# Bidirectional selective-scan block with adaptive layer norm and gated feed-forward network

A Trainium2 kernel in raw Bass, and a series of changes to it. Each change is traced through the code, then its result is given.

The kernel runs a software pipeline over 16 batch elements: a "pre" body, a "first" body, a loop of "mid" bodies, a "last" body and a "tail". Each body has 128 units in eight passes of 16, and the scan itself goes unit by unit: PE and the Vector engine drive, the Vector engine scans, Pool multiplies by the C rows, and PE sums into `y_ps`. Beside the scan, tables of side steps (`PE_P`, `PE_Q`, `ACT_SIDE`, `DVE_SIDE`, `POOL_SIDE`) place the projections, norms, transposes and feed-forward work at fixed units, most of them sharing the PSUM banks `p_ps` and `q_ps`. The sync queue issues loads and stores at fixed units of the same numbering, with its waits standing in program order among them. Ordering between engines is by semaphores: `Signal.done` and `Signal.before` compute the targets of the side steps from the step tables, and helpers built on `of_body` compute those of the scan.

## The inputs

The reference program's inputs, by name, type and shape:

~~~text
L0_attn_x: float32 [16, 512, 256]
L0_attn_ln1_w: float32 [256]
L0_attn_ln1_b: float32 [256]
L0_attn_ln2_w: float32 [256]
L0_attn_ln2_b: float32 [256]
L0_attn_m1_W_in: float32 [1024, 256]
L0_attn_m1_conv_w: float32 [512, 4]
L0_attn_m1_conv_b: float32 [512]
L0_attn_m1_W_xp: float32 [144, 512]
L0_attn_m1_W_dt: float32 [512, 16]
L0_attn_m1_dt_b: float32 [512]
L0_attn_m1_A_log: float32 [512, 64]
L0_attn_m1_D: float32 [512]
L0_attn_m1_W_out: float32 [256, 512]
L0_attn_m2_W_in: float32 [1024, 256]
L0_attn_m2_conv_w: float32 [512, 4]
L0_attn_m2_conv_b: float32 [512]
L0_attn_m2_W_xp: float32 [144, 512]
L0_attn_m2_W_dt: float32 [512, 16]
L0_attn_m2_dt_b: float32 [512]
L0_attn_m2_A_log: float32 [512, 64]
L0_attn_m2_D: float32 [512]
L0_attn_m2_W_out: float32 [256, 512]
L0_ffn_w1_w: float32 [1024, 256]
L0_ffn_w1_s: float32 [1024]
L0_ffn_w2_w: float32 [1024, 256]
L0_ffn_w2_s: float32 [1024]
L0_ffn_h1_w: float32 [1024, 1024]
L0_ffn_h1_s: float32 [1024]
L0_ffn_h2_w: float32 [1024, 1024]
L0_ffn_h2_s: float32 [1024]
L0_ffn_w3_w: float32 [256, 1024]
L0_ffn_w3_s: float32 [256]
L0_c: float32 [16, 256]
L0_wmod: float32 [256, 1536]
~~~

## The kernel

This version passes the check below. Parts that the changes do not touch are left out, as marked.

~~~python
from contextlib import ExitStack
import concourse.bass as bass
from concourse import mybir
F32 = mybir.dt.float32
F32R = mybir.dt.float32r
ALU = mybir.AluOpType
ACT = mybir.ActivationFunctionType
P = 128
BATCH, T, D = 16, 512, 256
E = 2 * D
N = 64
RANK = D // 16
HID = 1024
TAPS = 4
EPS = 1e-5
EC = E // P
DC = D // P
HC = HID // P
TT = T // P
PAD = TAPS - 1
UNITS = 2 * N
HALVES = 2 * UNITS
NG, NN, EG = 16, 4, 32
JC = P // EG
PASSES = 2 * EC
DRIVE_RING, STATE_RING, ROW_RING, V_RING, V_AHEAD, POOL_AHEAD = 2, 4, 2, 2, 5, 3
PE_UNITS = tuple(range(1, UNITS, 2))
DVE_UNITS = tuple(range(0, UNITS, 2))
TH = T // 2
NO_CARRY = 1e34
SETUP = 24
KIND_PARTS = {
    "pre": ("next",),
    "first": ("o0", "p1", "next"),
    "mid": ("early", "o0", "late", "p1", "next"),
    "last": ("early", "o0", "late", "p1"),
    "tail": ("early", "late"),
}
SCAN_PARTS = ("first", "mid", "last")
P1_AT, X_AT, NEXT_AT, O0_AT = 10, 64, 78, 68
PASS_AT, FIRST_PASS_AT = (3, 5, 7, 9), (118, 119, 120, 121)
O1_AT, MIX_AT, N_AT, PRE_AT = 3, 15, 24, (5, 7, 14)
FFN_AT = (("early", 26, 38, 55, 72), ("late", 77, 89, 106, 123))
UT_AT = (121, 8, 24, 41, 57, 73, 78, 95)
GAPS = {"p1": 3, "next": 3}
def projection_steps(part, s):
    gap = GAPS[part]
    pe = [(s, part, "T0", 1), (s + 1, part, "T1", 1)]
    act = [(s, part, "T0", 1), (s + 1, part, "T1", 1)]
    dve = []
    for m in range(EC):
        x = s + 2 + gap * m
        pe.append((x, part, f"X{m}", 1))
        act.append((x, part, f"X{m}", 1))
        pe += [(x + 1 + i, part, f"K{m}", i) for i in range(2)]
        act.append((x + 2, part, f"K{m}", 1))
    s += 2 + gap * (EC - 1)
    act.append((s + 3, part, "xc", 1))
    pe += [(s + 4, part, "BC", 0), (s + 5, part, "BC", 1)]
    act.append((s + 5, part, "BC", 1))
    dve.append((s + 6, part, "BC", 1))
    pe += [(s + 7, part, "CL", 0), (s + 8, part, "CL", 1)]
    act.append((s + 8, part, "CL", 2))
    pe += [(s + 9, part, "BT", 0), (s + 10, part, "BT", 1)]
    act.append((s + 10, part, "BT", 1))
    for m in range(EC):
        pe.append((s + 11 + m, part, f"D{m}", 1))
        act.append((s + 11 + m, part, f"D{m}", 2))
    act += [(s + 15, part, "exp", 1), (s + 15, part, "one", 1)]
    dve.append((s + 17, part, "rest", 1))
    act.append((s + 18, part, "ln", 1))
    pool = [(s + 18 + i, part, name, 1) for i, name in enumerate(("ra", "rb", "la", "lb", "ua", "ub"))]
    dve.append((s + 24, part, "cut", 1))
    for m in range(EC):
        pe.append((s + 24 + m, part, f"Z{m}", 1))
        act.append((s + 24 + m, part, f"Z{m}", 1))
    act.append((s + 28, part, "sz", 1))
    return pe, act, dve, pool
def norm_steps(part, name, s):
    dve = [(s, part, name + "_stats", TT), (s + 1, part, name + "_aggr", TT)]
    scaled = [(s + 4, part, "x_scale", 1), (s + 5, part, "x_shift", 1)] if name == "x" else []
    return [(s + 2, part, name + "_rstd", 9)] + scaled, [(s + 3, part, name + "_norm", TT)], dve
def side_steps():
    pe_p, act, dve, pe_q, pool = [], [], [], [], []
    for c in range(EC):
        dve.append((NG * (c + 1), "o0", f"Y0{c}", 1))
        dve.append((NG * (EC + c + 1), "o0", f"Y1{c}", 1) if c < EC - 1 else (0, "early", f"Y1{c}", 1))
    for i, name in enumerate(("O1a", "O1b")):
        pe_q += [(O1_AT + 2 * i, "early", name, 0), (O1_AT + 1 + 2 * i, "early", name, 1)]
        dve.append((O1_AT + 2 + 2 * i, "early", name, 1))
    pool += [(at, "early", f"pre{i}", 1) for i, at in enumerate(PRE_AT)]
    pool.append((MIX_AT, "early", "mix", 1))
    pool.append((MIX_AT + 1, "early", "mixed", 1))
    for k in range(DC):
        pe_q.append((N_AT + k, "early", f"N{k}", 1))
        act.append((N_AT + k, "early", f"N{k}", 1))
    for i, (part, f_at, h_at, g_at, w_at) in enumerate(FFN_AT):
        for m in range(HC):
            pe_q.append((f_at + m, part, f"F{i}{m}", 1))
            act.append((f_at + m, part, f"F{i}{m}", 2))
        act.append((f_at + HC, part, f"silu{i}", 1))
        pool += [(f_at + HC + 1 + j, part, f"glu{i}{j}", 1) for j in range(2)]
        for kind, s in (("H", h_at), ("G", g_at)):
            for m in range(HC):
                pe_q += [(s + 2 * m + j, part, f"{kind}{i}{m}", j) for j in range(2)]
                act.append((s + 2 * m + 1, part, f"{kind}{i}{m}", 1))
            act.append((s + 2 * HC, part, f"gelu{i}{kind}", 1))
        pe_q += [(w_at + j, part, f"W{i}", j // 3) for j in range(4)]
        dve.append((w_at + 4, part, f"W{i}", 1))
        pool.append((w_at + 4, part, f"add{i}", 1))
    for nth in range(PASSES):
        pe_p.append((UT_AT[nth], "o0" if nth else "next", f"UT{nth}", 1))
        act.append((UT_AT[nth], "o0" if nth else "next", f"UT{nth}", 1))
    for i, name in enumerate(("O0a", "O0b")):
        pe_p += [(O0_AT + 2 * i, "o0", name, 0), (O0_AT + 1 + 2 * i, "o0", name, 1)]
        act.append((O0_AT + 1 + 2 * i, "o0", name, 1))
    for part, name, s in (("early", "o", MIX_AT - 7), ("early", "n", MIX_AT + 3), ("next", "x", X_AT), ("next", "h", X_AT + 7)):
        a, b, c = norm_steps(part, name, s)
        pool += a
        act += b
        dve += c
    for part, s in (("p1", P1_AT), ("next", NEXT_AT)):
        a, b, c, d = projection_steps(part, s)
        pe_p += a
        act += b
        dve += c
        pool += d
    in_order = lambda steps: sorted(steps, key=lambda x: x[0])
    from_q = {x[1:3] for x in pe_q}
    act.sort(key=lambda x: x[1:3] not in from_q)
    return in_order(pe_p), in_order(pe_q), in_order(act), in_order(dve), in_order(pool)
PE_P, PE_Q, ACT_SIDE, DVE_SIDE, POOL_SIDE = side_steps()
CROWDED = tuple(u for u in DVE_UNITS if sum(x[0] in (u, u + 1) for x in PE_P + PE_Q) > 2)
# ... lines 134 to 141 left out
CHUNKS = chunks()
class At:
    def __init__(self, b, kind):
        self.b, self.kind = b, kind
    def has(self, part):
        return part in KIND_PARTS[self.kind]
class Signal:
    def __init__(self, sem, steps, by=1):
        self.sem, self.by = sem, by
        self.steps = steps
        self.total = {k: sum(n for _, part, _, n in steps if part in parts) for k, parts in KIND_PARTS.items()}
# ... lines 153 to 160 left out
    def done(self, at, part, name, k=None):
        count = 0
        for _, p, n, ops in self.steps:
            if p not in KIND_PARTS[at.kind]:
                continue
            if (p, n) == (part, name) and ops:
                return self.before(at) + self.by * (count + (ops if k is None else k + 1))
            count += ops
        raise KeyError((part, name))
def adaln_kernel(nc, x, win, wxp, wdt, wout, f1, h1, h2, w3, cols, rows, c_t, wmod, consts, spread_rows, out):
    ctx = ExitStack()
    with ctx:
        def sb(name, shape, dt=F32):
            return ctx.enter_context(nc.sbuf_tensor(name, shape, dt))
        def sem(name):
            return ctx.enter_context(nc.semaphore(name))
        skip_dram = nc.dram_tensor("skip_diag", (2, P, EC * P), F32, kind="Internal").ap()
        conv_dram = nc.dram_tensor("conv_taps", (2, P, EC * TAPS * P), F32, kind="Internal").ap()
        mod_dram = nc.dram_tensor("mod_rows", (BATCH, 6, D), F32, kind="Internal").ap()
        modc_dram = nc.dram_tensor("mod_cols", (BATCH, P, 2 * DC), F32, kind="Internal").ap()
        xn_dram = nc.dram_tensor("xn_rows", (BATCH, T, D), F32, kind="Internal").ap()
        ud_dram = nc.dram_tensor("ud_rows", (2, E, 2, T), F32, kind="Internal").ap()
        bc_dram = nc.dram_tensor("bc_rows", (2, N, T), F32, kind="Internal").ap()
# ... lines 184 to 250 left out
        driven = ctx.enter_context(nc.psum_tensor("driven", [P, DRIVE_RING, 2, T], F32))
        y_ps = ctx.enter_context(nc.psum_tensor("y_ps", [P, T], F32))
        b_ps = ctx.enter_context(nc.psum_tensor("b_ps", [P, T], F32))
        p_ps = ctx.enter_context(nc.psum_tensor("p_ps", [P, T], F32))
        q_ps = ctx.enter_context(nc.psum_tensor("q_ps", [P, T], F32))
# ... lines 256 to 284 left out
        def chunk_slot(at, part, name):
            if at.kind == "first":
                return 0
            if at.kind == "tail" and part == "late":
                return 1 - mid_slot[part, name]
            return mid_slot[part, name]
        class ChunkSignal:
            def __init__(self):
                self.sems = [sem("wq_in0"), sem("wq_in1")]
            def counts(self, kind):
                at = At(None, kind)
                n = [0, 0]
                for _, part, name, _ in CHUNKS:
                    if at.has(part):
                        n[chunk_slot(at, part, name)] += 1
                return n
# ... lines 301 to 314 left out
        def of_body(at, per_body, index):
            return at.b * per_body + index
        def last_user(k, ring, count):
            if k >= ring:
                return k - ring
            return max(r for r in range(count) if r % ring == k) - count
        def read_done(at, unit):
            return of_body(at, HALVES, 2 * unit + 2) + 2 * ROW_RING
        def slot_free(at, unit):
            return of_body(at, UNITS, unit - STATE_RING + 1) + STATE_RING
        def c_loaded(at, unit):
            return of_body(at, 16 * UNITS // ROW_RING, 16 * (unit // ROW_RING + 1))
        def pass_loaded(at, nth):
            return of_body(at, 64 * (PASSES // 2), 64 * (nth // 2 + 1))
        def pe_drives(at, unit, h):
            return of_body(at, 2 * len(PE_UNITS), 2 * (unit // 2) + h + 1) + 2 * V_RING
        def v_free(at, unit):
            return of_body(at, 2 * len(PE_UNITS), 2 * (unit // 2 - V_RING + 1)) + 2 * V_RING
        def v_count(at, unit):
            return of_body(at, len(PE_UNITS), len([u for u in PE_UNITS if u <= unit]))
        def dve_drives(at, unit, h):
            return of_body(at, 2 * len(DVE_UNITS), 2 * (unit // 2) + h + 1) + 1
        def u_rows(unit):
            return ud_rep[:, unit % UNITS // NG % 2, :, 0, :]
        def chunk_view(at, part, name):
            w = wq_sb[:, chunk_slot(at, part, name), :]
            if name[0] in "Ow":
                return w.rearrange("p (k n) -> p k n", k=4)
            if name[0] == "f":
                return w.rearrange("p (m w k n) -> p m w k n", m=2, w=2, k=DC)
            return w.rearrange("p (k n) -> p k n", k=HC)
        def bodies(eng, body):
            body(At(-1, "pre"))
            body(At(0, "first"))
            with eng.Fori(1, BATCH - 1) as b:
                body(At(b, "mid"))
            body(At(BATCH - 1, "last"))
            body(At(BATCH, "tail"))
        def last_unit(at):
            return UNITS if at.kind in SCAN_PARTS else 128
        def q_bank(at, part, name):
            if at.kind != "tail":
                return q_ps
            return (q_ps, p_ps)[[s[1:3] for s in PE_Q if at.has(s[1]) and s[3]].index((part, name)) % 2]
        block = ctx.enter_context(nc.Block())
        @block.sync
        def _(sp):
# ... lines 362 to 379 left out
            def wait(s, value):
                sp.wait_ge(s, value)
                sp.sem_inc(passed, 1)
            def rows_of(t, b):
                return t[bass.ds(b, 1)].rearrange("a (tt p) d -> p (a tt) d", p=P)
# ... lines 385 to 394 left out
            def load_wout(at):
                wait(pe_p.sem, pe_p.done(at, "p1", "Z3"))
                sp.dma_start(wp_sb[:].rearrange("p a k n -> p (a k n)"), wout[0]).then_inc(wp_in.sem, 16)
            def load_wdt(at, part):
                d = 1 if part == "p1" else 0
                wait(act_side.sem, act_side.done(at, part, "X3"))
                sp.dma_start(wdt_sb[d], wdt[:, d, :]).then_inc(wdt_in.sem, 16)
            def load_conv(at, part):
                if at.kind != "pre":
                    wait(ud_out.sem, ud_out.before(at) if part == "p1" else ud_out.done(at, "p1", "ud"))
                d = 1 if part == "p1" else 0
                sp.dma_start(dt_sb[:].rearrange("p c t -> p (c t)"), conv_dram[d]).then_inc(conv_in.sem, 16)
            def load_skip(at, part):
                d = 1 if part == "o0" else 0
                if at.kind != "pre":
                    wait(summed, of_body(at, UNITS, NG * (EC - 1 if d else PASSES - 1) + 1) + STATE_RING)
                sp.dma_start(skip_w[:].rearrange("p c n -> p (c n)"), skip_dram[d]).then_inc(skip_in.sem, 16)
            def load_wxp(at, part):
                d = 1 if part == "p1" else 0
                if at.kind != "pre":
                    if d == 0:
                        wait(dve_side.sem, dve_side.done(at, "o0", f"Y0{EC - 1}"))
                    elif at.kind != "first":
                        wait(dve_side.sem, dve_side.done(at, "early", f"Y1{EC - 1}"))
                sp.dma_start(wxp_sb[d], wxp[:, d]).then_inc(wxp_in.sem, 16)
            def load_chunk(at, i):
# ... lines 421 to 441 left out
            def load_u(at, nth):
                if nth % EC == 0:
                    wait(ud_out.sem, ud_out.done(at, "p1" if nth else "next", "ud"))
                if at.kind != "pre":
                    wait(pe_p.sem, pe_p.done(at, "o0", f"UT{(nth - 1) % PASSES}") if nth != 1 else pe_p.before(at))
                sp.dma_start(u_nat[:], ud_dram[nth // EC, nth % EC * P:(nth % EC + 1) * P, 0, :]).then_inc(u_in.sem, 16)
            def store_bc(at, part):
                if at.kind != "pre":
                    wait(was_read, read_done(at, UNITS // 2 - 1 if part == "next" else -1))
                wait(act_side.sem, act_side.done(at, part, "CL"))
                sp.dma_start(bc_dram[1 if part == "p1" else 0], c_sb).then_inc(bc_out.sem, 16)
            def store_ud(at, part, m):
                d = 1 if part == "p1" else 0
                if m == 0:
                    if at.kind != "pre":
                        wait(scanned, of_body(at, HALVES, 0 if d else 2 * N) + DRIVE_RING)
                    wait(dve_side.sem, dve_side.done(at, part, "cut"))
                to = ud_dram[d, m * P:(m + 1) * P]
                sp.dma_start(to[:, 0, :], u_sb[:, m, :]).then_inc(ud_out.sem, 16)
                sp.dma_start(to[:, 1, :], dt_sb[:, m, :]).then_inc(ud_out.sem, 16)
            def load_pass(at, nth, j):
                if j == 0:
                    if at.kind != "pre":
                        wait(scanned, of_body(at, HALVES, 2 * NG * (nth - 1)) + DRIVE_RING)
                    if nth % EC == 0:
                        wait(ud_out.sem, ud_out.done(at, "p1" if nth == EC else "next", "ud"))
                d, c = nth // EC % 2, nth % EC
                rows = ud_dram[d, c * P + EG * j:c * P + EG * (j + 1)].rearrange("e s t -> e (s t)")
                sp.dma_start(ud_rep[:, nth % 2, j].rearrange("p s t -> p (s t)"),
                             rows.unsqueeze(1).to_broadcast([EG, NN, 2 * T])).then_inc(ud_in[nth % 2], 16)
            def load_next(at):
                if at.kind != "pre":
                    wait(pe_p.sem, pe_p.done(at, "p1", "T1"))
                    wait(xn_out.sem, xn_out.before(at))
                    wait(dve_side.sem, dve_side.before(at))
                nxt = at.b + 1
                sp.dma_start(xa[:], rows_of(x, nxt)).then_inc(x_in.sem, 16)
                sp.dma_start(mod_p[:], mod_dram[bass.ds(nxt, 1), 0:2, :].rearrange("a s d -> (a s) d")
                             .partition_broadcast(P)).then_inc(modp_in.sem, 16)
            def store_xn(at):
                wait(act_side.sem, act_side.done(at, "next", "h_norm"))
                sp.dma_start(rows_of(xn_dram, at.b + 1), xa[:]).then_inc(xn_out.sem, 16)
            def load_previous(at):
                wait(out_stored.sem, out_stored.before(at) + 16)
                wait(xn_out.sem, xn_out.before(at))
                prev = at.b - 1
                sp.dma_start(xn_q[:], rows_of(xn_dram, prev)).then_inc(q_in.sem, 16)
                sp.dma_start(x_q[:], rows_of(x, prev)).then_inc(q_in.sem, 16)
                sp.dma_start(mod_q[:], mod_dram[bass.ds(prev, 1), 2:6, :].rearrange("a s d -> (a s) d")
                             .partition_broadcast(P)).then_inc(q_in.sem, 16)
                sp.dma_start(mod_c[:], modc_dram[bass.ds(prev, 1)].rearrange("a p s -> (a p) s")).then_inc(q_in.sem, 16)
            def store_out(at):
                wait(pool_side.sem, pool_side.done(at, "late", "add1"))
                sp.dma_start(rows_of(out, at.b - 1), x_q[:]).then_inc(out_stored.sem, 16)
            def body(at):
                for unit in range(UNITS):
# ... lines 498 to 504 left out
                    if unit + 3 in UT_AT and at.has("o0" if UT_AT.index(unit + 3) else "next"):
                        load_u(at, UT_AT.index(unit + 3))
                    if unit % NG in PASS_AT and unit < UNITS - NG and at.kind in SCAN_PARTS:
                        load_pass(at, unit // NG + 1, PASS_AT.index(unit % NG))
                    if unit == P1_AT + 11 + 3 * GAPS["p1"] and at.has("p1"):
                        store_bc(at, "p1")
                    if 0 <= unit - P1_AT - 3 * GAPS["p1"] - 27 < EC and at.has("p1"):
                        store_ud(at, "p1", unit - P1_AT - 3 * GAPS["p1"] - 27)
                    if unit == NEXT_AT + 11 + 3 * GAPS["next"] and at.has("next"):
                        store_bc(at, "next")
                    if 0 <= unit - NEXT_AT - 3 * GAPS["next"] - 27 < EC and at.has("next"):
                        store_ud(at, "next", unit - NEXT_AT - 3 * GAPS["next"] - 27)
                    if unit in FIRST_PASS_AT and at.has("next"):
                        load_pass(at, PASSES, FIRST_PASS_AT.index(unit))
                    if unit == max(P1_AT - 5, 0) and at.has("p1"):
                        load_wp(at, "p1", 0)
                    if unit == P1_AT + 3 + 3 * GAPS["p1"] and at.has("p1"):
                        load_wp(at, "p1", 1)
# ... lines 523 to 526 left out
                    if unit == NEXT_AT - 4 and at.has("next"):
                        load_conv(at, "next")
                    if unit == P1_AT and at.has("p1"):
                        load_wxp(at, "p1")
                    if unit == NEXT_AT and at.has("next"):
                        load_wxp(at, "next")
                    if unit == P1_AT + 30 + 3 * GAPS["p1"] and at.has("o0"):
                        load_wout(at)
                    if unit == X_AT - 8 and at.has("next"):
                        load_next(at)
                    if unit == NG * (EC - 1) + 4 and at.has("o0"):
                        load_skip(at, "o0")
                    if unit == NG * (PASSES - 1) + 4 and at.has("next"):
# ... lines 540 to 554 left out
        def _(pe):
# ... lines 556 to 572 left out
            def bank_free(at, stream, part, name):
# ... lines 574 to 581 left out
                elif at.kind not in ("pre", "first"):
                    pe.wait_ge(act_side.sem, act_side.before(at))
                    pe.wait_ge(dve_side.sem, dve_side.before(at))
                elif at.kind == "first":
                    pe.wait_ge(act_side.sem, act_side.before(at))
            def project(at, part, name, quarter):
# ... lines 588 to 634 left out
                elif name[0] == "O":
                    half = "ab".index(name[2])
                    if half == 0 and quarter == 0:
                        pe.wait_ge(dve_side.sem, dve_side.done(at, part, f"Y0{EC - 1}"))
                        pe.wait_ge(wp_in.sem, wp_in.done(at, part, "wout"))
                    w = wp_sb[:].rearrange("p a k n -> p (a k n)").rearrange("p (k n) -> p k n", k=EC)
# ... lines 641 to 712 left out
            def side(at, unit):
                for steps, signal, emit in ((PE_Q, pe_q, network), (PE_P, pe_p, project)):
                    for s, part, name, n in steps:
                        if s != unit or not at.has(part):
                            continue
                        first = min(x[0] for x in steps if x[1:3] == (part, name))
                        mm = emit(at, part, name, s - first)
                        if n:
                            mm.then_inc(signal.sem, 1)
# ... lines 722 to 744 left out
            def accumulate(at, unit):
                k = unit % UNITS
                nth, g = k // NG, k % NG
                if g == 0:
# ... lines 749 to 753 left out
                    if c == 0:
# ... lines 755 to 757 left out
                        else:
                            pe.wait_ge(pool_side.sem, pool_side.before(at))
                    pe.matmul(y_ps[:], skip_w[:, c, :], xc_sb[d][:, c, :], start=True, stop=False)
                pe.wait_ge(was_read, read_done(at, unit))
# ... lines 762 to 791 left out
        def _(act):
# ... lines 793 to 804 left out
            def side(at, unit):
                for s, part, name, _ in ACT_SIDE:
                    if s == unit and at.has(part):
                        step(at, part, name)
            def step(at, part, name):
                done = act_side.sem
                def after_pe(signal):
                    act.wait_ge(signal.sem, signal.done(at, part, name))
                if name.endswith("norm"):
                    i = 0 if part == "next" else 1
                    src, dst = {"o": (o_sb, o_sb), "n": (x_q, o_sb), "x": (xa, xa), "h": (xa, xa)}[name[0]]
                    act.wait_ge(pool_side.sem, pool_side.done(at, part, name[0] + "_rstd"))
                    for tt in range(TT):
                        act.activation(dst[:, tt, :], src[:, tt, :], ACT.Identity, scale=rstd[:, i, tt:tt + 1],
                                       bias=less_mean[:, i, tt:tt + 1]).then_inc(done, 1)
                elif part in ("p1", "next"):
                    d = 1 if part == "p1" else 0
                    kind, m = name[0], (int(name[1]) if name[1:].isdigit() else 0)
                    if kind == "T":
                        after_pe(pe_p)
                        act.activation(x_t[:, m, :], p_ps[:], ACT.Identity, scale=ln1[:, 0, m:m + 1], bias=ln1[:, 1, m:m + 1]).then_inc(done, 1)
                    elif kind == "X":
                        after_pe(pe_p)
                        if m == 0 and at.kind != "pre":
                            act.wait_ge(ud_out.sem, ud_out.before(at) if d else ud_out.done(at, "p1", "ud"))
                            if d == 0:
                                act.wait_ge(pe_p.sem, pe_p.done(at, "o0", "O0b"))
                            elif at.kind != "first":
                                act.wait_ge(pe_q.sem, pe_q.done(at, "early", "O1b"))
                        act.activation(u_sb[:, m, :], p_ps[:], ACT.Copy).then_inc(done, 1)
                    elif kind == "K":
                        after_pe(pe_p)
                        act.activation(xc_sb[d][:, m, :], p_ps[:], ACT.Identity, bias=conv_b[:, d, m:m + 1]).then_inc(done, 1)
                    elif name == "xc":
                        act.wait_ge(done, act_side.done(at, part, "K3"))
                        act.activation(xc_sb[d][:], xc_sb[d][:], ACT.Silu).then_inc(done, 1)
                    elif name == "BC":
                        after_pe(pe_p)
# ... lines 843 to 857 left out
                    elif kind == "D":
                        after_pe(pe_p)
                        if m == 0:
                            act.wait_ge(bc_out.sem, bc_out.done(at, part, "bc"))
                        act.activation(dt_sb[:, m, :], p_ps[:], ACT.Relu, bias=dt_b[:, d, m:m + 1]).then_inc(done, 1)
                        act.activation(u_sb[:, m, :], p_ps[:], ACT.Abs, bias=dt_b[:, d, m:m + 1]).then_inc(done, 1)
                    elif name == "exp":
                        act.wait_ge(done, act_side.done(at, part, "D3"))
                        act.activation(u_sb, u_sb, ACT.Exp, scale=-1.0).then_inc(done, 1)
                    elif name == "one":
                        act.wait_ge(done, act_side.done(at, part, "exp"))
                        act.activation(sz_sb[d][:], u_sb, ACT.Identity, bias=one).then_inc(done, 1)
                    elif name == "ln":
                        act.wait_ge(dve_side.sem, dve_side.done(at, part, "rest", 0))
                        act.activation(sz_sb[d][:], sz_sb[d][:], ACT.Ln).then_inc(done, 1)
                    elif kind == "Z":
                        after_pe(pe_p)
                        if m == 0:
                            act.wait_ge(pool_side.sem, pool_side.done(at, part, "lb"))
                        act.activation(sz_sb[d][:, m, :], p_ps[:], ACT.Copy).then_inc(done, 1)
                    else:
                        act.wait_ge(done, act_side.done(at, part, "Z3"))
                        act.activation(sz_sb[d][:], sz_sb[d][:], ACT.Silu).then_inc(done, 1)
                elif name[0] == "U":
                    after_pe(pe_p)
# ... lines 883 to 891 left out
                elif name[0] == "F":
                    after_pe(pe_q)
                    m = int(name[2])
                    if m == 0 and (name[1] == "1" or at.kind != "first"):
                        act.wait_ge(pool_side.sem, pool_side.done(at, "early", "add0") if name[1] == "1"
                                    else pool_side.before(at))
                    for which, hid in enumerate((hid1, hid2)):
                        act.activation(hid[:, m, :], q_bank(at, part, name)[:, which * TH:(which + 1) * TH], ACT.Identity,
                                       scale=scales[:, which, m:m + 1]).then_inc(done, 1)
                elif name.startswith("silu"):
                    act.wait_ge(done, act_side.done(at, part, f"F{name[4]}{HC - 1}"))
                    act.activation(hid1[:], hid1[:], ACT.Silu).then_inc(done, 1)
                elif name[0] in "HG":
                    after_pe(pe_q)
                    m, s = int(name[2]), 2 if name[0] == "H" else 3
                    if name[0] == "H" and m == 0:
                        act.wait_ge(pool_side.sem, pool_side.done(at, part, f"glu{name[1]}1"))
                    act.activation((hid2 if s == 2 else hid1)[:, m, :], q_bank(at, part, name)[:, 0:TH], ACT.Identity,
                                   scale=scales[:, s, m:m + 1]).then_inc(done, 1)
                elif name.startswith("gelu"):
                    act.wait_ge(done, act_side.done(at, part, f"{name[5]}{name[4]}{HC - 1}"))
                    hid = hid2 if name[5] == "H" else hid1
                    act.activation(hid[:], hid[:], ACT.Gelu).then_inc(done, 1)
                else:
                    after_pe(pe_p)
                    i = "ab".index(name[2])
                    if i == 0 and at.kind != "first":
                        act.wait_ge(pe_q.sem, pe_q.done(at, "early", "N1"))
                    act.activation(o_sb[:, 2 * i:2 * i + 2, :], p_ps[:].rearrange("p (a n) -> p a n", a=2),
                                   ACT.Copy).then_inc(done, 1)
# ... lines 922 to 932 left out
            def make_v(at, unit, part):
                nth, g = unit % UNITS // NG, unit % NG
                if part == 0:
                    act.wait_ge(pe_driven, v_free(at, unit))
                    if g == 1:
                        act.wait_ge(act_side.sem, act_side.done(at, "o0" if nth else "next", f"UT{nth}")
                                    if nth or unit >= UNITS else act_side.before(at))
                for tt in (2,) if part else (0, 1):
# ... lines 941 to 946 left out
            def in_scan(at, unit):
                return at.kind in SCAN_PARTS if unit < UNITS else at.has("next")
# ... lines 949 to 965 left out
        def _(dve):
            made = [0]
            def setup(ins):
                made[0] += 1
                ins.then_inc(setup_dve, 1)
                dve.wait_ge(setup_dve, made[0])
# ... lines 972 to 1004 left out
            def side(at, unit):
                for s, part, name, n in DVE_SIDE:
                    if s == unit and at.has(part):
                        step(at, part, name, n)
            at_unit = {f"Y{nth // EC}{nth % EC}": NG * (nth + 1) % UNITS for nth in range(PASSES)}
            def step(at, part, name, n_ops):
                k = [0]
                def emit(ins, settle=False):
                    ins.then_inc(dve_side.sem, 1)
                    k[0] += 1
                    if settle:
                        dve.wait_ge(dve_side.sem, dve_side.done(at, part, name, k[0] - 1))
                def own(earlier):
                    dve.wait_ge(dve_side.sem, dve_side.done(at, part, earlier))
                if name[0] == "Y":
                    d, c = int(name[1]), int(name[2])
                    dve.wait_ge(summed, of_body(at, UNITS, at_unit[name]) + STATE_RING)
                    if c == 0:
                        dve.wait_ge(act_side.sem, act_side.done(at, "p1", "sz") if d else act_side.before(at))
                    dst = xc_sb[0][:, c, :] if d == 0 else xc_sb[1][:, c, ::-1]
                    emit(dve.tensor_tensor(dst, y_ps[:], sz_sb[d][:, c, :], ALU.mult))
# ... lines 1026 to 1030 left out
                elif name[1:2] == "_":
# ... lines 1032 to 1034 left out
                    if name[2:] == "stats":
                        if kind == "x":
                            dve.wait_ge(x_in.sem, x_in.done(at, "next", "x"))
                        if kind == "n":
                            dve.wait_ge(pool_side.sem, pool_side.done(at, "early", "mixed"))
                        if kind == "o":
                            own("O1b")
                        if kind == "h":
                            dve.wait_ge(pool_side.sem, pool_side.done(at, part, "x_shift"))
                        for tt in range(TT):
                            emit(dve.bn_stats(stats[:, i, tt, :], src[:, tt, :]))
                    elif name[2:] == "aggr":
                        own(kind + "_stats")
                        dve.sem_inc(passed, 1)
                        for tt in range(TT):
                            emit(dve.bn_aggr(mv[:, i, tt, :], stats[:, i, tt, :]))
                elif name in ("W0", "W1"):
                    i = int(name[1])
                    dve.wait_ge(pe_q.sem, pe_q.done(at, part, name))
                    tmp = hid2[:, 0:2, :]
                    emit(dve.tensor_tensor(tmp, q_bank(at, part, name)[:].rearrange("p (a n) -> p a n", a=2),
                                           mod_q[:, 3, :].unsqueeze(1).to_broadcast([P, 2, D]), ALU.mult))
                else:
                    d = 1 if part == "p1" else 0
                    if name == "BC":
                        dve.wait_ge(act_side.sem, act_side.done(at, part, name))
                        emit(dve.scalar_tensor_tensor(b_parts[d][:], p_ps[:], lower, b_parts[d][:].bitcast(F32),
                                                      ALU.mult, ALU.subtract))
                    elif name == "rest":
                        dve.wait_ge(act_side.sem, act_side.done(at, part, "one"))
                        emit(dve.scalar_tensor_tensor(u_sb, sz_sb[d][:], 1.0, u_sb, ALU.subtract, ALU.subtract))
                    else:
                        dve.wait_ge(pool_side.sem, pool_side.done(at, part, "ub"))
                        emit(dve.memset(dt_sb[:, :, 0:1], NO_CARRY))
                assert k[0] == n_ops, (name, k[0], n_ops)
            def drive(at, unit, h):
                nth = unit % UNITS // NG
# ... lines 1072 to 1076 left out
                dve.tensor_tensor(driven[:, h], u_rows(unit)[:, 2 * h:2 * h + 2],
                                  b_ps[:].unsqueeze(1).to_broadcast([P, 2, T]), ALU.mult).then_inc(dve_driven, 1)
            def scan(at, q):
                unit, h = q // 2, q % 2
# ... lines 1081 to 1086 left out
                dve.tensor_tensor_scan(flat, flat, driven[:, q % DRIVE_RING].rearrange("p j t -> p (j t)"), 0.0,
                                       ALU.mult, ALU.add).then_inc(scanned, 1)
            def body(at):
                scans = at.kind in SCAN_PARTS
# ... lines 1091 to 1103 left out
        def _(pool):
            pool.sem_inc(was_read, 2 * ROW_RING)
            def read(at, q):
# ... lines 1107 to 1111 left out
                pool.tensor_tensor(part, part, c_rep[:, unit % ROW_RING, :].unsqueeze(1).to_broadcast([P, 2, T]),
                                   ALU.mult).then_inc(was_read, 1)
            def step(at, part, name):
                done = pool_side.sem
                if name.endswith("rstd"):
                    i, k = (0 if part == "next" else 1), [0]
                    def emit(ins):
                        ins.then_inc(done, 1)
                        k[0] += 1
                        if k[0] < 9:
                            pool.wait_ge(done, pool_side.done(at, part, name, k[0] - 1))
                    pool.wait_ge(dve_side.sem, dve_side.done(at, part, name[0] + "_aggr"))
                    mean, v, r, nb = mv[:, i, :, 0], mv[:, i, :, 1], rstd[:, i, :], less_mean[:, i, :]
                    t, ve = newton[:, i, :], stats[:, i, :, 1]
# ... lines 1126 to 1128 left out
                    emit(pool.tensor_tensor(t, t, ve, ALU.mult))
                    emit(pool.tensor_tensor(t, three.to_broadcast([P, TT]), t, ALU.subtract))
                    emit(pool.tensor_tensor(r, r, half.to_broadcast([P, TT]), ALU.mult))
                    emit(pool.tensor_tensor(r, r, t, ALU.mult))
                    emit(pool.tensor_tensor(nb, mean, r, ALU.mult))
                    emit(pool.tensor_tensor(nb, zero.to_broadcast([P, TT]), nb, ALU.subtract))
                def over_tiles(row):
                    return row.unsqueeze(1).to_broadcast([P, TT, D])
                if name == "x_scale":
                    pool.wait_ge(modp_in.sem, modp_in.done(at, "next", "modp"))
                    pool.wait_ge(act_side.sem, act_side.done(at, part, "x_norm"))
                    pool.tensor_tensor(xa[:], xa[:], over_tiles(mod_p[:, 1, :]), ALU.mult).then_inc(done, 1)
                if name == "x_shift":
                    pool.wait_ge(done, pool_side.done(at, part, "x_scale"))
                    pool.tensor_tensor(xa[:], xa[:], over_tiles(mod_p[:, 0, :]), ALU.add).then_inc(done, 1)
                if name == "mix":
                    pool.wait_ge(q_in.sem, q_in.done(at, "early", "q"))
                    pool.wait_ge(act_side.sem, act_side.done(at, "early", "o_norm"))
                    pool.tensor_tensor(o_sb[:], o_sb[:], over_tiles(mod_q[:, 0, :]), ALU.mult).then_inc(done, 1)
                if name.startswith("pre"):
                    if name == "pre0":
                        pool.wait_ge(q_in.sem, q_in.done(at, "early", "q"))
                        pool.tensor_tensor(xn_q[:], xn_q[:], over_tiles(mod_q[:, 1, :]), ALU.mult).then_inc(done, 1)
                    elif name == "pre1":
                        pool.tensor_tensor(x_q[:], x_q[:], over_tiles(mod_q[:, 2, :]), ALU.add).then_inc(done, 1)
                    else:
                        pool.wait_ge(done, pool_side.done(at, part, "pre1"))
                        pool.tensor_tensor(x_q[:], x_q[:], xn_q[:], ALU.add).then_inc(done, 1)
                if name.startswith("add"):
                    i = int(name[3])
                    pool.wait_ge(dve_side.sem, dve_side.done(at, part, f"W{i}"))
                    dst = x_q[:, 2 * i:2 * i + 2, :]
                    pool.tensor_tensor(dst, dst, hid2[:, 0:2, :], ALU.add).then_inc(done, 1)
                if name == "mixed":
                    pool.wait_ge(done, pool_side.done(at, part, "pre2"))
                    pool.wait_ge(done, pool_side.done(at, part, "mix"))
                    pool.tensor_tensor(x_q[:], x_q[:], o_sb[:], ALU.add).then_inc(done, 1)
                if name.startswith("glu"):
                    pool.wait_ge(act_side.sem, act_side.done(at, part, f"silu{name[3]}"))
                    h = slice(4 * int(name[4]), 4 * int(name[4]) + 4)
                    pool.tensor_tensor(hid1[:, h, :], hid1[:, h, :], hid2[:, h, :], ALU.mult).then_inc(done, 1)
                if part in ("p1", "next") and name[0] in "rlu" and name[1:] in ("a", "b"):
                    d, c = (1 if part == "p1" else 0), (slice(0, 2) if name[1] == "a" else slice(2, EC))
                    if name == "ra":
                        pool.wait_ge(dve_side.sem, dve_side.done(at, part, "rest"))
                    if name == "la":
                        pool.wait_ge(act_side.sem, act_side.done(at, part, "ln"))
                    if name[0] == "l":
                        pool.wait_ge(done, pool_side.done(at, part, "r" + name[1]))
                    if name[0] == "u":
                        pool.wait_ge(done, pool_side.done(at, part, "l" + name[1]))
                    if name[0] == "r":
                        pool.tensor_tensor(dt_sb[:, c], dt_sb[:, c], u_sb[:, c], ALU.subtract).then_inc(done, 1)
                    elif name[0] == "l":
                        pool.tensor_tensor(dt_sb[:, c], dt_sb[:, c], sz_sb[d][:, c], ALU.add).then_inc(done, 1)
                    else:
                        pool.tensor_tensor(u_sb[:, c], dt_sb[:, c], xc_sb[d][:, c], ALU.mult).then_inc(done, 1)
            def side(at, unit):
                for s, part, name, _ in POOL_SIDE:
                    if s == unit and at.has(part):
                        step(at, part, name)
            def make_v(at, unit):
                nth, g = unit % UNITS // NG, unit % NG
                pool.wait_ge(pe_driven, v_free(at, unit))
                if g == 1:
                    pool.wait_ge(act_side.sem, act_side.done(at, "o0" if nth else "next", f"UT{nth}"))
                pool.tensor_tensor(v_sb[:, unit // 2 % V_RING, TT - 1].rearrange("p j e n -> p (j e) n"),
                                   u_t[:, nth % 2, TT - 1, :].unsqueeze(2).to_broadcast([P, P, NN]),
                                   b_t[:, nth // EC, TT - 1, NN * g:NN * (g + 1)].unsqueeze(1).to_broadcast([P, P, NN]),
                                   ALU.mult).then_inc(v_pooled, 1)
            def body(at):
                for unit in range(UNITS):
# ... lines 1201 to 1208 left out
_ORDER = ["x", "win", "wxp", "wdt", "wout", "f1", "h1", "h2", "w3", "cols", "rows", "c_t", "wmod", "consts", "spread_rows"]
def kernel(**inputs):
# ... lines 1211 to 1219 left out
    proj = np.concatenate([RANK + np.tile(np.arange(N).reshape(NN, 1, -1), (1, 2, 1)).reshape(-1),
# ... lines 1221 to 1223 left out
    arrays = {
# ... lines 1225 to 1242 left out
        "spread_rows": (np.where(np.arange(P) % EG >= EG // 2, 1, -1)[:, None] * np.tile(np.tile(np.eye(EG // 2).reshape(-1, NN, 1, NN), (1, 1, EG, 1)).reshape(EG // 2, -1), (2 * NN, 1))).astype(np.float32),
# ... lines 1244 to 1246 left out
    for name in _ORDER:
        a = np.ascontiguousarray(arrays[name])
        data[f"in_{name}"] = a
        args.append(nc.dram_tensor(f"in_{name}", a.shape, mybir.dt.from_np(a.dtype), kind="ExternalInput").ap())
    out = nc.dram_tensor("out", (BATCH, T, D), F32, kind="ExternalOutput").ap()
# ... lines 1252 to 1255 left out
~~~

## The check

Each version is built for the chip and then run in the instruction-level simulator with its race detector on. The run must end, and the outputs must be finite and agree with the reference within bounds. A version can fail by a data race (a PSUM bank conflict among them), a semaphore race, a deadlock, NaN or inf, wrong values, a read of memory that it has not written, or a refusal by the build. The simulator fills memory that was never written with NaN and refuses most reads of bytes that still belong to an earlier tile.

## Change 1, to the kernel above

~~~diff
--- before.py
+++ after.py
@@ -78,8 +78,9 @@
     return pe, act, dve, pool
 def norm_steps(part, name, s):
     dve = [(s, part, name + "_stats", TT), (s + 1, part, name + "_aggr", TT)]
-    scaled = [(s + 4, part, "x_scale", 1), (s + 5, part, "x_shift", 1)] if name == "x" else []
-    return [(s + 2, part, name + "_rstd", 9)] + scaled, [(s + 3, part, name + "_norm", TT)], dve
+    if name == "x":
+        dve += [(s + 4, part, "x_scale", 1), (s + 5, part, "x_shift", 1)]
+    return [(s + 2, part, name + "_rstd", 9)], [(s + 3, part, name + "_norm", TT)], dve
 def side_steps():
     pe_p, act, dve, pe_q, pool = [], [], [], [], []
     for c in range(EC):
@@ -89,7 +90,7 @@
         pe_q += [(O1_AT + 2 * i, "early", name, 0), (O1_AT + 1 + 2 * i, "early", name, 1)]
         dve.append((O1_AT + 2 + 2 * i, "early", name, 1))
     pool += [(at, "early", f"pre{i}", 1) for i, at in enumerate(PRE_AT)]
-    pool.append((MIX_AT, "early", "mix", 1))
+    dve.append((MIX_AT, "early", "mix", 1))
     pool.append((MIX_AT + 1, "early", "mixed", 1))
     for k in range(DC):
         pe_q.append((N_AT + k, "early", f"N{k}", 1))
@@ -530,7 +531,7 @@
                         load_wxp(at, "p1")
                     if unit == NEXT_AT and at.has("next"):
                         load_wxp(at, "next")
-                    if unit == P1_AT + 30 + 3 * GAPS["p1"] and at.has("o0"):
+                    if unit == P1_AT + 28 + 3 * GAPS["p1"] and at.has("o0"):
                         load_wout(at)
                     if unit == X_AT - 8 and at.has("next"):
                         load_next(at)
@@ -1016,6 +1017,8 @@
                         dve.wait_ge(dve_side.sem, dve_side.done(at, part, name, k[0] - 1))
                 def own(earlier):
                     dve.wait_ge(dve_side.sem, dve_side.done(at, part, earlier))
+                def over_tiles(row):
+                    return row.unsqueeze(1).to_broadcast([P, TT, D])
                 if name[0] == "Y":
                     d, c = int(name[1]), int(name[2])
                     dve.wait_ge(summed, of_body(at, UNITS, at_unit[name]) + STATE_RING)
@@ -1040,7 +1043,7 @@
                         if kind == "o":
                             own("O1b")
                         if kind == "h":
-                            dve.wait_ge(pool_side.sem, pool_side.done(at, part, "x_shift"))
+                            own("x_shift")
                         for tt in range(TT):
                             emit(dve.bn_stats(stats[:, i, tt, :], src[:, tt, :]))
                     elif name[2:] == "aggr":
@@ -1048,6 +1051,17 @@
                         dve.sem_inc(passed, 1)
                         for tt in range(TT):
                             emit(dve.bn_aggr(mv[:, i, tt, :], stats[:, i, tt, :]))
+                    elif name[2:] == "scale":
+                        dve.wait_ge(modp_in.sem, modp_in.done(at, "next", "modp"))
+                        dve.wait_ge(act_side.sem, act_side.done(at, part, "x_norm"))
+                        emit(dve.tensor_tensor(xa[:], xa[:], over_tiles(mod_p[:, 1, :]), ALU.mult))
+                    else:
+                        own("x_scale")
+                        emit(dve.tensor_tensor(xa[:], xa[:], over_tiles(mod_p[:, 0, :]), ALU.add))
+                elif name == "mix":
+                    dve.wait_ge(q_in.sem, q_in.done(at, "early", "q"))
+                    dve.wait_ge(act_side.sem, act_side.done(at, "early", "o_norm"))
+                    emit(dve.tensor_tensor(o_sb[:], o_sb[:], over_tiles(mod_q[:, 0, :]), ALU.mult))
                 elif name in ("W0", "W1"):
                     i = int(name[1])
                     dve.wait_ge(pe_q.sem, pe_q.done(at, part, name))
@@ -1132,20 +1146,9 @@
                     emit(pool.tensor_tensor(r, r, t, ALU.mult))
                     emit(pool.tensor_tensor(nb, mean, r, ALU.mult))
                     emit(pool.tensor_tensor(nb, zero.to_broadcast([P, TT]), nb, ALU.subtract))
-                def over_tiles(row):
-                    return row.unsqueeze(1).to_broadcast([P, TT, D])
-                if name == "x_scale":
-                    pool.wait_ge(modp_in.sem, modp_in.done(at, "next", "modp"))
-                    pool.wait_ge(act_side.sem, act_side.done(at, part, "x_norm"))
-                    pool.tensor_tensor(xa[:], xa[:], over_tiles(mod_p[:, 1, :]), ALU.mult).then_inc(done, 1)
-                if name == "x_shift":
-                    pool.wait_ge(done, pool_side.done(at, part, "x_scale"))
-                    pool.tensor_tensor(xa[:], xa[:], over_tiles(mod_p[:, 0, :]), ALU.add).then_inc(done, 1)
-                if name == "mix":
-                    pool.wait_ge(q_in.sem, q_in.done(at, "early", "q"))
-                    pool.wait_ge(act_side.sem, act_side.done(at, "early", "o_norm"))
-                    pool.tensor_tensor(o_sb[:], o_sb[:], over_tiles(mod_q[:, 0, :]), ALU.mult).then_inc(done, 1)
                 if name.startswith("pre"):
+                    def over_tiles(row):
+                        return row.unsqueeze(1).to_broadcast([P, TT, D])
                     if name == "pre0":
                         pool.wait_ge(q_in.sem, q_in.done(at, "early", "q"))
                         pool.tensor_tensor(xn_q[:], xn_q[:], over_tiles(mod_q[:, 1, :]), ALU.mult).then_inc(done, 1)
@@ -1161,7 +1164,7 @@
                     pool.tensor_tensor(dst, dst, hid2[:, 0:2, :], ALU.add).then_inc(done, 1)
                 if name == "mixed":
                     pool.wait_ge(done, pool_side.done(at, part, "pre2"))
-                    pool.wait_ge(done, pool_side.done(at, part, "mix"))
+                    pool.wait_ge(dve_side.sem, dve_side.done(at, part, "mix"))
                     pool.tensor_tensor(x_q[:], x_q[:], o_sb[:], ALU.add).then_inc(done, 1)
                 if name.startswith("glu"):
                     pool.wait_ge(act_side.sem, act_side.done(at, part, f"silu{name[3]}"))
~~~

The `x_scale`, `x_shift` and `mix` steps move from the Pool engine to the Vector engine, with their waits, and `load_wout` is issued two units earlier. Two things are to be checked: whether every access to `xa` and `o_sb` around the moved steps is ordered through `dve_side`, and whether `Z3` can complete without any DMA that the sync queue issues after `load_wout`.

`x_norm` on ACT writes `xa`; `x_scale` at unit 68 waits for it on `act_side` and for `mod_p` on `modp_in`. `x_shift` calls `own("x_scale")`, `h_stats` calls `own("x_shift")`, and `h_norm`, the next writer, waits for `h_rstd`, which waits for `h_aggr`. `mix` waits for `q_in` and `o_norm`. `mixed` waits on `dve_side` for `mix`, `n_stats` waits for `mixed`, and `n_norm` rewrites `o_sb` only after `n_rstd`. Every hand-over of `xa` and `o_sb` has a count behind it.

`load_wout` stands at unit 47, and PE emits `Z3` at unit 48. Behind it come `store_ud` for m = 2 and 3 (units 48, 49) and `load_pass` of pass 4 from unit 51. The drain of `Z0` waits for `lb`, a chain back through `ln`, `rest` and `D3` to `bc_out`, raised by `store_bc` at unit 30. The second `load_wp` is at unit 22, and pass 3, which unit 48 opens, loads at units 35 to 41. These all precede `load_wout`, and no load printed behind it feeds PE by unit 48, so its wait is met.

Verdict: it passes the check.

Result: the version passed the check.

## Change 2, on top of change 1

~~~diff
--- before.py
+++ after.py
@@ -37,11 +37,11 @@
     "tail": ("early", "late"),
 }
 SCAN_PARTS = ("first", "mid", "last")
-P1_AT, X_AT, NEXT_AT, O0_AT = 10, 64, 78, 68
+P1_AT, X_AT, NEXT_AT, O0_AT = 12, 64, 78, 68
 PASS_AT, FIRST_PASS_AT = (3, 5, 7, 9), (118, 119, 120, 121)
 O1_AT, MIX_AT, N_AT, PRE_AT = 3, 15, 24, (5, 7, 14)
 FFN_AT = (("early", 26, 38, 55, 72), ("late", 77, 89, 106, 123))
-UT_AT = (121, 8, 24, 41, 57, 73, 78, 95)
+UT_AT = (121, 10, 26, 41, 57, 73, 77, 95)
 GAPS = {"p1": 3, "next": 3}
 def projection_steps(part, s):
     gap = GAPS[part]
@@ -531,7 +531,7 @@
                         load_wxp(at, "p1")
                     if unit == NEXT_AT and at.has("next"):
                         load_wxp(at, "next")
-                    if unit == P1_AT + 28 + 3 * GAPS["p1"] and at.has("o0"):
+                    if unit == P1_AT + 30 + 3 * GAPS["p1"] and at.has("o0"):
                         load_wout(at)
                     if unit == X_AT - 8 and at.has("next"):
                         load_next(at)
~~~

`P1_AT` moves from 10 to 12, three entries of `UT_AT` shift, and the offset of `load_wout` returns to 30. Two things are to be checked: whether `UT6` writes its `u_t` slot only after the last `make_v` read of the pass that held it, and whether all `p1` stores of `store_ud` are issued before `load_pass` waits on `ud_out` for them.

`UT6` writes `u_t` slot 6 % 2 = 0, which the `make_v` calls for pass 4 (units 64 to 79) read, and it now stands at unit 77. That is the first place. `UT6` belongs to `o0`, so it first runs in the "first" body, and the sync queue must bring that body past unit 51 before unit 77 can be reached.

`store_ud` for `p1` runs where `unit - P1_AT - 3 * GAPS["p1"] - 27` is 0 to 3: 12 + 9 + 27 gives units 48 to 51. `load_pass` runs where `unit % NG in PASS_AT`; unit 51 is 48 + 3, so it calls pass 4 with j = 0. As `nth % EC == 0`, it waits for `ud_out.done(at, "p1" ...)`, eight stores of 16, or 128 for the part.

In `body` the `load_pass` test is printed ahead of the `store_ud` test. At unit 51 only m = 0, 1 and 2 have been issued: six DMAs, 96. The missing 32 come from m = 3, behind the wait on the same queue. The sync queue waits for itself, its later loads never start, and the scan engines run dry.

Verdict: it deadlocks.

Result: the version deadlocked.

~~~text
DeadlockException: Deadlock detected!
simulate(): machine quiescent with 36 timeline(s) still parked — deadlock:
  core 0 I-13030: parked on SemWait { wait: SyncWait { sync_type: semaphore, id: 114, ant_name: Some("summed"), wait_mode: sem_ge_imm, wait_value: Some(59), wait_reg: None }, receive_overhead_ns: 8 }
  core 0 I-13031: parked on DeviceAcquire { device: Engine { engine: Activation, component: WAIT_STAGE }, role: OTHER, parts: DeviceParts { mask: 65535, mode: 0 } }
  core 0 I-13032: parked on DeviceAcquire { device: Engine { engine: Activation, component: WAIT_STAGE }, role: OTHER, parts: DeviceParts { mask: 65535, mode: 0 } }
  core 0 I-13033: parked on DeviceAcquire { device: Engine { engine: Activation, component: WAIT_STAGE }, role: OTHER, parts: DeviceParts { mask: 65535, mode: 0 } }
[cut]
~~~

## Change 3, to the kernel above

~~~diff
--- before.py
+++ after.py
@@ -37,7 +37,7 @@
     "tail": ("early", "late"),
 }
 SCAN_PARTS = ("first", "mid", "last")
-P1_AT, X_AT, NEXT_AT, O0_AT = 10, 64, 78, 68
+P1_AT, X_AT, NEXT_AT, O0_AT = 12, 64, 80, 68
 PASS_AT, FIRST_PASS_AT = (3, 5, 7, 9), (118, 119, 120, 121)
 O1_AT, MIX_AT, N_AT, PRE_AT = 3, 15, 24, (5, 7, 14)
 FFN_AT = (("early", 26, 38, 55, 72), ("late", 77, 89, 106, 123))
~~~

`P1_AT` moves from 10 to 12 and `NEXT_AT` from 78 to 80, while `UT_AT`, `PASS_AT` and `FIRST_PASS_AT` stay. Two things are to be checked: whether the sync queue issues every `store_ud` of a part before `load_pass` or `load_u` waits on that part's full `ud_out` count, and whether `UT2` and `UT7` use `p_ps` outside any unfinished `K3` or `BC` group.

With `NEXT_AT` at 80, `store_ud` for `next` runs at units 80 + 9 + 27 = 116 to 119, two DMAs of 16 each time. `UT0` stays at unit 121, so `unit + 3 in UT_AT` calls `load_u(at, 0)` at unit 118, in the "pre" body already. Since `0 % EC == 0`, it waits for `ud_out.done(at, "next", "ud")`: eight stores, 128. The `load_u` test is printed ahead of `store_ud` in `body`, so only m = 0 and 1 are issued by then, four DMAs, 64. The stores of m = 2 and 3 stand behind the wait on the same queue. The sync queue waits for itself; `u_nat` is never loaded, `UT0` never drains, and Pool's `make_v` at g = 1 waits for it without end.

A second fault of this kind lies in the "first" body: `p1` stores at 48 to 51 against `load_pass` of pass 4 at 51. "pre" runs earlier and stops first.

`UT2` at 24 sorts ahead of `K3` (24, 25), and `UT7` at 95 ahead of `BC` (95, 96); both stay outside open groups.

Verdict: it deadlocks.

Result: the version deadlocked.

~~~text
DeadlockException: Deadlock detected!
simulate(): machine quiescent with 16 timeline(s) still parked — deadlock:
  Core 0: SP waits for an instruction of its own.
  The program has branches, so an instruction said to be still to come may never run.
  Core 0: SP is stuck at I-94 (EventSemaphore, just before kernel.py:447): ud_out (Sem119) is 64 and must be >= 128. SP I-96 (DMACopy, kernel.py:460) would add 16, but comes 2 instructions after this wait, on the same engine; 43 more instructions would add to it.
  Core 0: PL is stuck at I-22787 (TensorTensor, kernel.py:1195): act_side (Sem124) is 39 and must be >= 40. ACT I-12272 (Activation, kernel.py:857) would add 1, but ACT is stuck at it; 440 more instructions would add to it.
~~~

## Change 4, on top of change 1

~~~diff
--- before.py
+++ after.py
@@ -41,7 +41,7 @@
 PASS_AT, FIRST_PASS_AT = (3, 5, 7, 9), (118, 119, 120, 121)
 O1_AT, MIX_AT, N_AT, PRE_AT = 3, 15, 24, (5, 7, 14)
 FFN_AT = (("early", 26, 38, 55, 72), ("late", 77, 89, 106, 123))
-UT_AT = (121, 8, 24, 41, 57, 73, 78, 95)
+UT_AT = (121, 10, 26, 41, 57, 73, 78, 97)
 GAPS = {"p1": 3, "next": 3}
 def projection_steps(part, s):
     gap = GAPS[part]
@@ -531,7 +531,7 @@
                         load_wxp(at, "p1")
                     if unit == NEXT_AT and at.has("next"):
                         load_wxp(at, "next")
-                    if unit == P1_AT + 28 + 3 * GAPS["p1"] and at.has("o0"):
+                    if unit == P1_AT + 30 + 3 * GAPS["p1"] and at.has("o0"):
                         load_wout(at)
                     if unit == X_AT - 8 and at.has("next"):
                         load_next(at)
~~~

Three entries of `UT_AT` move two units later, to 10, 26 and 97, and the offset of `load_wout` returns to 30. Two things are to be checked: whether no `UT` transpose enters `p_ps` between the first and last matmul of a projection step such as `BC` or `CL`, and whether each `UT` result reaches `u_t` before `make_v` of its pass reads it.

`p_ps` holds 512 fp32 values per partition, one PSUM bank, and the steps of `PE_P` take turns in it. With `P1_AT` at 10, `BC` has matmuls at units 25 and 26, and only the second is counted. `UT2` now stands at 26. The UT entries are appended before the projections and the sort is stable, so the order is `BC` opening, `UT2`, `BC` closing. The step counted just before `BC` is thus `UT2`, and `BC` takes the bank from it once ACT has drained it.

In the "first" body `UT1`, `T0`, `T1`, four `X`, four `K` and `xc` make 12 `act_side` counts; the drain of `UT2` is the 13th, which `BC` needs at unit 25. That drain runs `after_pe(pe_p)` for the 12th `pe_p` count, the transpose at unit 26, behind `BC`. PE has raised 11. PE waits for ACT, and ACT for PE; a `make_v` ahead of that drain on ACT, waiting on `pe_driven`, can stop ACT before it even reaches the drain.

`UT7` at 97 splits `CL` (96, 97) likewise, later in the body. At the second place `make_v` waits for `UT2` at g = 1, which keeps that read ordered.

Verdict: it deadlocks.

Result: the version deadlocked.

~~~text
DeadlockException: Deadlock detected!
simulate(): machine quiescent with 14 timeline(s) still parked — deadlock:
  Core 0: PE waits for ACT, ACT waits for PE.
  The program has branches, so an instruction said to be still to come may never run.
  Core 0: PE is stuck at I-3212 (EventSemaphore, just before kernel.py:628): act_side (Sem124) is 52 and must be >= 53. ACT I-12653 (Activation, kernel.py:887) would add 1, but comes 9 instructions after I-12643, where ACT is stuck; 427 more instructions would add to 
~~~
